# A change to a kernel

A Trainium2 kernel in raw Bass. Each change is traced through the code before it is run; then its result is given, and at the end why.

## The inputs

From the reference program:

~~~python
kernel_name = 'mk_prb_d1_jaxref_r8_3b02d2'
~~~

The reference program's inputs, by name, type and shape:

~~~text
L0_attn_hidden_states: float32 [2, 512, 512]
L0_attn_in_proj_w: float32 [18560, 512]
L0_attn_conv_w: float32 [10240, 1, 4]
L0_attn_conv_b: float32 [10240]
L0_attn_dt_bias: float32 [128]
L0_attn_A_log: float32 [128]
L0_attn_D: float32 [128]
L0_attn_norm_weight: float32 [8192]
L0_attn_out_proj_w: float32 [512, 8192]
L0_ffn_W: float32 [512, 512]
L0_ffn_b: float32 [512]
L0_ffn_A: float32 [8, 512, 16]
L0_ffn_B: float32 [8, 16, 512]
L0_ffn_p_scores: float32 [8]
~~~

## The kernel

This version passes the check below. Parts that the changes do not touch are left out, as marked.

~~~python
from contextlib import ExitStack
import concourse.bass as bass
from concourse import mybir
F32 = mybir.dt.float32
F32R = mybir.dt.float32r
BF16 = mybir.dt.bfloat16
ALU = mybir.AluOpType
ACT = mybir.ActivationFunctionType
AX_X = mybir.AxisListType.X
P = 128
BATCH = 2
SEQ = 512
T = BATCH * SEQ
HID = 512
KT = HID // P
HEADS = 128
HD = 64
NS = 128
G = 8
INTER = HEADS * HD
TAPS = 4
CH = 128
NC = SEQ // CH
TC = T // CH
TILES = INTER // P
RG = 8
KG = TILES // RG
# ... lines 28 to 34 left out
PAR_B, PAR_C = TILES, TILES + G
W_BIAS, W_D = TAPS, TAPS + 1
CREDIT = 2
def mm3(pe, out, a_hi, a_lo, b_hi, b_lo, first, last):
    pe.matmul(out, a_hi, b_hi, start=first, stop=False)
    pe.matmul(out, a_hi, b_lo, start=False, stop=False)
    return pe.matmul(out, a_lo, b_hi, start=False, stop=last)
def layer_kernel(nc, x, w_pairs, w_dt, params, dt_bias, a_log, norm_w, w_out,
# ... lines 43 to 46 left out
    with ExitStack() as top:
        sems = ExitStack()
        top.enter_context(sems)
        def sem(name):
            return sems.enter_context(nc.semaphore(name))
        def alloc(stack):
            def sb(name, shape, dt=F32):
                return stack.enter_context(nc.sbuf_tensor(name, shape, dt))
# ... lines 55 to 57 left out
        ffn_stored, pieces_stored = sem("ffn_stored"), sem("pieces_stored")
        gated_stored = [sem(f"gated_stored{b}") for b in range(BATCH)]
        sb, _ = alloc(top)
        x_hi = sb("x_hi", [P, KT, T], F32R)
        x_lo = sb("x_lo", [P, KT, T], F32R)
        cb = sb("cb", [P, BATCH, G, NC, CH])
        yg = sb("yg", [P, BATCH, SEQ])
        nw = sb("nw", [P, TILES])
        nw_now = sb("nw_now", [P, 2, KG])
# ... lines 67 to 72 stand in the diff
        s4 = {n: sem("b4_" + n) for n in ("hi", "sq", "lo", "red", "sum_full", "ms", "root", "rs", "out_full", "added",
                                          "o_hi", "o_lo", "nw")}
        o_loaded = [sem(f"o_loaded{half}") for half in range(BATCH)]
        nw_loaded, first_loaded = sem("nw_loaded"), sem("first_loaded")
        LEND = 16
        def at4(n):
            return n + (1 + LEND)
# ... lines 80 to 82 left out
        with ExitStack() as front:
            sb, _ = alloc(front)
            ident = sb("ident", [P, P])
            tri = sb("tri", [P, P])
            par = sb("par", [P, TILES + 2 * G, 8])
# ... lines 88 to 97 left out
            bank = pb("bank", [P, 8, SEQ])
            proj_bank = bank[:, 0:2]
# ... lines 100 to 112 left out
            def project(pe, bank, slot, z, b):
                toks = slice(b * SEQ, (b + 1) * SEQ)
                for k in range(KT):
                    last = mm3(pe, bank, w_hi[:, slot, z, k], w_lo[:, slot, z, k],
                               x_hi[:, k, toks], x_lo[:, k, toks], k == 0, k == KT - 1)
                return last
            with ExitStack() as one:
# ... lines 120 to 127 left out
                after = sb("after", [P, P])
                ones = sb("ones", [P, P])
                wd = sb("wd", [P, KT, HEADS])
                wd_hi = sb("wd_hi", [P, KT, HEADS], F32R)
                wd_lo = sb("wd_lo", [P, KT, HEADS], F32R)
# ... lines 133 to 136 left out
                fa_hi = sb("fa_hi", [P, KT, EXPERTS * RANK], F32R)
                fa_lo = sb("fa_lo", [P, KT, EXPERTS * RANK], F32R)
                fb = sb("fb", [EXPERTS * RANK, HID])
                fp = sb("fp", [EXPERTS * RANK, 1])
                bias = sb("bias", [P, HID])
                ut = sb("ut", [P, T])
                junk = sb("junk", [P, HID])
# ... lines 144 to 150 stand in the diff
                x_loaded = [sem(f"x_loaded{i}") for i in range(4)]
                dtw_loaded, ffn_loaded = sem("dtw_loaded"), sem("ffn_loaded")
                masks = sem("masks")
# ... lines 154 to 159 stand in the diff
                dve1, mag_done, dt_done, a_done = sem("dve1"), sem("mag_done"), sem("dt_done"), sem("a_done")
                cst_full, cs_full, dec_full, whole_full = sem("cst_full"), sem("cs_full"), sem("dec_full"), sem("whole_full")
                decays, pieces_done, zx_done = sem("decays"), sem("pieces_done"), sem("zx_done")
# ... lines 163 to 165 left out
                def _(sp):
                    xv = x.rearrange("(c p) d -> p c d", p=P)
# ... lines 168 to 174 stand in the diff
                    sp.dma_start(fb[:], f_bm).then_inc(ffn_loaded, 16)
                    sp.dma_start(fp[:], f_p).then_inc(ffn_loaded, 16)
                    sp.dma_start(bias[:], f_b.partition_broadcast(P)).then_inc(ffn_loaded, 16)
                    sp.dma_start(par[:], params).then_inc(ffn_loaded, 16)
                    load_pair(sp, 0)
                    load_pair(sp, 1)
                    for c in range(TC):
                        sp.wait_ge(ffn_ready, c + 1)
                        sp.dma_start(ffn_dram[c * CH:(c + 1) * CH], m_sb[:, c]).then_inc(ffn_stored, 16)
# ... lines 184 to 217 left out
                def _(act):
# ... lines 219 to 226 left out
                    act.wait_ge(dtw_loaded, 48)
                    act.activation(wd_hi[:], wd[:], ACT.Copy).then_inc(hi1, 1)
# ... lines 229 to 232 left out
                    act.activation(fw_hi[:], fw[:], ACT.Copy).then_inc(hi1, 1)
                    act.activation(fa_hi[:], fa[:], ACT.Copy).then_inc(hi1, 1)
# ... lines 235 to 240 stand in the diff
                    act.wait_ge(mag_done, 1)
                    act.activation(mag, mag, ACT.Exp, scale=-1.0).then_inc(mag_done, 1)
                    for i in range(2):
                        act.wait_ge(u_full, i + 1)
                        act.activation(ut[:, bass.ts(i, SEQ)], bank[:, 2 + i], ACT.Copy, scale=fp[:]).then_inc(u_ready, 1)
                    for c in range(TC):
                        act.wait_ge(m_full, c + 1)
                        act.activation(m_sb[:, c], bank[:, 6 + c % 2], ACT.Copy).then_inc(m_done, 1)
# ... lines 249 to 267 left out
                def _(dve):
# ... lines 269 to 278 left out
                    def normalize(half):
# ... lines 280 to 292 left out
                        link(dve.scalar_tensor_tensor(ln[:, 2, four], ln[:, 3, four], 1.5, ln[:, 2, four], ALU.add, ALU.mult))
# ... lines 294 to 297 left out
                    normalize(1)
                    x_low(1)
# ... lines 300 to 310 stand in the diff
                    link(dve.reciprocal(sq, ratio))
                    z_out(0)
# ... lines 313 to 340 left out
                    for c in range(TC):
                        dve.wait_ge(zx_done, c + 1)
                        dve.scalar_tensor_tensor(m_sb[:, c], m_sb[:, c], gam[:, 0, c:c + 1], xt[:, c],
                                                 ALU.mult, ALU.add).then_inc(ffn_ready, 1)
                @block.tensor
                def _(pe):
                    pe.wait_ge(masks, 7)
                    for i in range(8):
                        k, half = i % KT, i // KT
                        pe.wait_ge(xn_ready, 4 * half + 4)
                        for c in range(4):
# ... lines 352 to 364 stand in the diff
                        for k in range(KT):
# ... lines 366 to 371 stand in the diff
                            pe.wait_ge(z_done, c - 1)
                            pe.wait_ge(m_done, c - 1)
                        for k in range(KT):
                            last = mm3(pe, bank[:, 4 + c % 2], x_hi[:, k, tok], x_lo[:, k, tok], fw_hi[:, k], fw_lo[:, k],
                                       k == 0, k == KT - 1)
                        last.then_inc(z_full, 1)
                        pe.wait_ge(u_ready, 1 + c // NC)
                        pe.matmul(bank[:, 6 + c % 2], ut[:, tok], fb[:], start=True, stop=True).then_inc(m_full, 1)
                    pe.wait_ge(dt_done, 1)
                    for c in range(TC):
                        last = pe.matmul(bank[:, c // NC, bass.ts(c % NC, HEADS)], after[:], dtr[:, c], start=True, stop=True)
                    last.then_inc(dec_full, 1)
                    pe.wait_ge(u_ready, 2)
                    for b in range(BATCH):
                        last = pe.matmul(bank[:, 2 + b], ones[:], dtr[:, NC * b:NC * (b + 1)], start=True, stop=True)
                    last.then_inc(whole_full, 1)
                    pe.wait_ge(z_done, TC)
                    for c in range(TC):
                        last = pe.matmul(bank[:, 4 + c // NC, bass.ts(c % NC, CH)], dtr[:, c], tri[:], start=True, stop=True)
                    last.then_inc(cst_full, 1)
                    pe.wait_ge(m_done, TC)
                    for c in range(TC):
                        last = pe.matmul(bank[:, 6 + c // NC, bass.ts(c % NC, HEADS)], tri[:], dtr[:, c], start=True, stop=True)
                    last.then_inc(cs_full, 1)
                    pe.wait_ge(ring["lo"], 1)
                    for f in range(4):
                        pe.wait_ge(decays, f + 1)
                        project(pe, bank[:, f], 0, f // 2, f % 2).then_inc(filled2, 1)
                bb.close()
# ... lines 401 to 411 stand in the diff
                sp.dma_start(seg_l[6:9, slot], rows.rearrange("h j n -> j h n")).then_inc(seg_loaded[slot], 16)
            def tap_first(act, dst, bank, now, done):
                act.activation(dst, bank, ACT.Identity, scale=now[:, TAPS - 1:TAPS],
                               bias=now[:, W_BIAS:W_BIAS + 1]).then_inc(done, 1)
            def taps_rest(dve, dst, bank, now, taps, before):
                for back in range(1, TAPS):
                    if back > 1:
                        dve.wait_ge(taps, before + back - 1)
# ... lines 420 to 425 stand in the diff
                par_now = sb("par_now2", [P, 2, 2, 8])
# ... lines 427 to 433 stand in the diff
                    with eng.Fori(0, G // 2 - 1) as r:
                        for k in range(2):
                            one_group(r * 2 + k, k)
                    for k in range(2):
                        one_group(G - 2 + k, k)
# ... lines 439 to 446 left out
                def _(pe):
# ... lines 448 to 455 left out
                    def products(g, k):
# ... lines 457 to 459 left out
                        for b in range(BATCH):
                            for c in range(NC - 1):
                                last = pe.transpose(turn_bank[:, b, bass.ts(c, CH)], bc[:, k, 1, bass.ts(NC * b + c, CH)], ident[:])
                            last.then_inc(turned, 1)
                        if not isinstance(g, int) or g >= 1:
                            pe.wait_ge(cb_read, g)
                        for c in range(TC):
                            last = pe.matmul(cb_bank[:, c // NC, bass.ts(c % NC, CH)], bc[:, k, 1, bass.ts(c, CH)],
                                             bc[:, k, 0, bass.ts(c, CH)], start=True, stop=True)
                        last.then_inc(cb_full, 1)
                    def one(g, k):
# ... lines 471 to 476 stand in the diff
                        one(r * 2 + 2, 0)
                    pe.wait_ge(ring["lo"], G + 1)
                    for b in range(BATCH):
# ... lines 480 to 485 stand in the diff
                        for f in range(4):
                            z, b = f // 2, f % 2
                            dst = bc[:, k, z, bass.ts(b, SEQ)]
                            act.wait_ge(filled2, g * 4 + f + 1)
                            if f == 0 and (not isinstance(g, int) or g >= 2):
# ... lines 491 to 497 stand in the diff
                                    split_hi(act, g + 1, 1 - k)
# ... lines 499 to 501 left out
                    def silu(g, k, f):
# ... lines 503 to 508 stand in the diff
                        convs(r * 2 + 2, 0)
# ... lines 510 to 515 stand in the diff
                        for f in range(4):
                            z, b = f // 2, f % 2
                            dve.wait_ge(tap0, g * 4 + f + 1)
                            taps_rest(dve, bc[:, k, z, bass.ts(b, SEQ)], fill_bank[f], par_now[:, k, z], taps,
                                      (g * 4 + f) * (TAPS - 1))
                    def keep(g, k):
                        for b in range(BATCH):
                            dve.wait_ge(turned, g * 2 + b + 1)
                            dve.tensor_scalar(b_tok[:, b, :, bass.ds(g, 1), :].rearrange("p c g n -> p c (g n)"),
                                              turn_bank[:, b, 0:(NC - 1) * CH].rearrange("p (c n) -> p c n", n=NS),
                                              1.0, None, ALU.mult).then_inc(turned_read, 1)
                        dve.wait_ge(cb_full, g + 1)
                        dve.tensor_tensor(cb[:, :, bass.ds(g, 1)].rearrange("p b g c l -> p b (g c) l"),
                                          cb_bank[:].rearrange("p b (c l) -> p b c l", l=CH),
                                          tri[:].rearrange("p (b c l) -> p b c l", b=1, c=1).to_broadcast([P, BATCH, NC, CH]),
                                          ALU.mult).then_inc(cb_read, 1)
# ... lines 532 to 537 stand in the diff
                    dve.wait_ge(pieces_stored, 16)
                    keep(0, 0)
# ... lines 540 to 551 stand in the diff
                        split_lo(pool, g + 2, k)
                        if not isinstance(g, int) or g + 2 < G:
                            pool.wait_ge(taps, (g * 4 + 4) * (TAPS - 1))
                            take(g + 2, k)
                        pool.wait_ge(act_done, g * 4 + 2)
# ... lines 557 to 584 stand in the diff
                            tile(r * BODY + q, q, True, True)
# ... lines 586 to 588 left out
                head = lambda a, t: a[:, :, bass.ds(t * 2, 2)].rearrange("p c (h o) -> p c h o", o=1)
# ... lines 590 to 593 left out
                def _(sp):
# ... lines 595 to 597 left out
                    def tile(t, q, more, more2):
# ... lines 599 to 606 left out
                        for half in range(BATCH):
                            if isinstance(t, int) and t == TILES - BODY + HALF:
                                sp.dma_start(o_half[half], w_out[0, :, half * HALF:(half + 1) * HALF]).then_inc(o_loaded[half], 16)
                            if more and not more2:
                                sp.dma_start(g_first[half], gated_dram[0:KG, :, bass.ts(half, CH)].rearrange("k p n -> p k n")).then_inc(first_loaded, 16)
# ... lines 612 to 618 stand in the diff
                                pe.wait_ge(ring["lo"], t + (G + 1))
                            if z == 0:
                                pe.wait_ge(s["gate_ready"], at("gate_ready", t * 2 + (b - 2)))
                            else:
                                pe.wait_ge(s["taps"], at("taps", t * 2 + b))
                        toks = slice(b * SEQ, (b + 1) * SEQ)
                        for k in ks:
                            last = mm3(pe, proj_bank[:, b], w_hi[:, slot, z, k], w_lo[:, slot, z, k],
                                       x_hi[:, k, toks], x_lo[:, k, toks], k == 0, k == KT - 1)
                        if ks[-1] == KT - 1:
                            last.then_inc(s["filled"] if z == 0 else gate_filled, 1)
                    def turn_hs(t, q, b):
# ... lines 631 to 633 left out
                        for c in range(NC):
                            last = pe.transpose(turn_bank[:, c], hs[:, q % 2, b, bass.ts(c, CH)], ident[:])
                        last.then_inc(s["hs_turned"], 1)
                    def segs(t, q, b):
# ... lines 638 to 641 left out
                        for c in range(NC):
                            last = pe.matmul(seg_bank[:, c], seg_s[:, q % 2, bass.ts(NC * b + c, CH)],
                                             seg_l[:, q % 2, :, bass.ts(NC * b + c, CH)], start=True, stop=True)
                        last.then_inc(s["seg_full"], 1)
                    def states(t, q, b):
# ... lines 647 to 649 left out
                        for c in range(NC - 1):
                            last = pe.matmul(state_bank[:, c], b_tok[:, b, c, q], xw[:, b, c], start=True, stop=True)
                        last.then_inc(s["states_full"], 1)
                    def diag(t, q, b):
# ... lines 654 to 657 left out
                        for c in range(NC):
                            for h in range(2):
                                last = pe.matmul(diag_bank[bass.ts(h, HD), c], xd[:, b, c, bass.ts(h, HD)],
                                                 em[:, b, h, c], start=True, stop=True)
                        last.then_inc(s["diag_full"], 1)
                    def off(t, q, b):
                        u = t * 2 + b
                        pe.wait_ge(s["prev_steps"], at("prev_steps", u))
                        pe.wait_ge(s["y_added"], at("y_added", u - 1))
                        for c in range(NC - 1):
                            last = pe.matmul(off_bank[:, c], c_ch[:, q, b, c], prev[:, b, c], start=True, stop=True)
                        last.then_inc(s["off_full"], 1)
                    def turn_y(t, q, b):
                        u = t * 2 + b
                        pe.wait_ge(s["y_ready"], at("y_ready", u))
                        for c in range(NC - 1):
# ... lines 674 to 681 stand in the diff
                        turn_hs(t, q, 1)
# ... lines 683 to 690 left out
                    def tile(t, q, more, more2):
# ... lines 692 to 707 left out
                        fill(t + 1, slot, 1, 1, range(2))
                        off(t, q, 1)
                        fill(t + 1, slot, 1, 1, range(2, KT))
                        turn_y(t, q, 1)
# ... lines 712 to 722 stand in the diff
                        act.wait_ge(s["diag_full"], at("diag_full", u - 2))
                        act.activation(seg_bank[:], seg_bank[:], ACT.Abs).then_inc(s["abs_done"], 1)
                        act.wait_ge(s["abs_done"], at("abs_done", u))
                        act.activation(em[:, b].rearrange("p h c l -> p c h l"), seg_bank[:], ACT.Exp, scale=-1.0).then_inc(s["exp_done"], 1)
                    def first_state(t, b):
                        u = t * 2 + b
# ... lines 729 to 744 stand in the diff
                        if more:
# ... lines 746 to 749 left out
                        if more2:
                            act.wait_ge(gate_filled, t * 2 + 2)
# ... lines 752 to 762 stand in the diff
                        u = t * 2 + 2 + b
# ... lines 764 to 770 stand in the diff
                        act.activation(gate[:, nxt, b], proj_bank[:, b], ACT.Silu).then_inc(s["gate_ready"], 1)
                    rounds(act, tile)
                    lend4(act, "o_hi")
                    act.wait_ge(s4["nw"], at4(0))
                    for half in range(BATCH):
                        act.wait_ge(o_loaded[half], 16)
                    act.wait_ge(gate_filled, 2 * TILES)
                    for i in range(KG):
# ... lines 779 to 789 stand in the diff
                        dve.wait_ge(s["diag_full"], at("diag_full", u - 2))
                        dve.wait_ge(s["xw_ready"], at("xw_ready", u - 2))
                        dve.tensor_tensor(by_head(xd[:, b]), by_head(turn_bank[:]),
                                          head(dt[:, NC * b:NC * (b + 1)], t).to_broadcast([P, NC, 2, HD]),
                                          ALU.mult).then_inc(s["xd_ready"], 1)
                    def mix(t, q, b):
                        u = t * 2 + b
                        dve.wait_ge(s["exp_done"], at("exp_done", u))
# ... lines 798 to 811 left out
                    def join(t, b):
                        u = t * 2 + b
                        dve.wait_ge(s["off_full"], at("off_full", u))
                        dve.wait_ge(s["y_turned"], at("y_turned", u - 2))
                        dve.tensor_tensor(by_head(y[:, b]), by_head(off_bank[:, 0:NC - 1]),
                                          head(from_start[:, b], t).to_broadcast([P, NC - 1, 2, HD]),
                                          ALU.mult).then_inc(s["y_ready"], 1)
                    def skip(t, q, b):
                        u = t * 2 + b
# ... lines 821 to 827 stand in the diff
                        u = t * 2 + b
                        dve.wait_ge(s["y_turned"], at("y_turned", u))
                        dve.wait_ge(s["skip_added"], at("skip_added", u))
                        dve.tensor_tensor(yg[:, b, CH:], yg[:, b, CH:], off_bank[:, 0:NC - 1].rearrange("p c l -> p (c l)"),
                                          ALU.add).then_inc(s["y_added"], 1)
                    def lows(tiles):
                        for i in tiles:
                            dve.wait_ge(s4["o_hi"], at4(i))
                            dve.scalar_tensor_tensor(o_lo0[:, i], o_raw[i], nw_now[:, 0, i:i + 1],
                                                     o_hi0[:, i].bitcast(F32), ALU.mult, ALU.subtract).then_inc(s4["o_lo"], 1)
# ... lines 838 to 845 stand in the diff
                        scale_hs(t, 1)
# ... lines 847 to 851 left out
                        lows(range(0, 1))
                        add(t, 0)
                        skip(t, q, 1)
                        lows(range(1, 2))
# ... lines 856 to 874 stand in the diff
                        join(t, 1)
                        add(t, 1)
                    rounds(dve, tile)
                @block.gpsimd
                def _(pool):
                    lend(pool, "xw_ready", "gated")
                    def decay(t, b):
                        u = t * 2 + b
                        pool.wait_ge(s["xd_ready"], at("xd_ready", u))
                        pool.wait_ge(s["states_full"], at("states_full", u - 2))
# ... lines 885 to 887 left out
                    def gating(t, q, b):
                        u = t * 2 + b
# ... lines 890 to 902 stand in the diff
                            split_lo(pool, t + (G + 2), q % 2)
# ... lines 904 to 907 left out
        with ExitStack() as four:
# ... lines 909 to 917 left out
            o_lo = [o_lo0, sb("o_lo1", [P, KG, HID], F32R)]
# ... lines 919 to 1006 left out
            def _(dve):
# ... lines 1008 to 1030 left out
                def weights_lo(j, k, i):
                    dve.wait_ge(s4["o_hi"], at4(j * KG + i))
                    dve.scalar_tensor_tensor(o_lo[k][:, i], o_raw[i], nw_now[:, k, i:i + 1],
                                             o_hi[k][:, i].bitcast(F32), ALU.mult, ALU.subtract).then_inc(s4["o_lo"], 1)
                def take(j, k):
                    dve.tensor_scalar(nw_now[:, k], nw[:, bass.ds(j * KG, KG)], 1.0, None, ALU.mult).then_inc(s4["nw"], 1)
                def group(j, k):
                    if not isinstance(j, int) or j + 1 < RG:
                        take(j + 1, 1 - k)
                    for c in range(TC):
                        n = j * TC + c
                        dve.wait_ge(s4["hi"], at4(n))
                        dve.tensor_tensor(g_lo[:, c % GB], chunk(n, c),
                                          g_hi[:, c % GB].bitcast(F32), ALU.subtract).then_inc(s4["lo"], 1)
# ... lines 1045 to 1050 stand in the diff
                            finish(n - 2, (c - 2) % TC)
                        if not isinstance(j, int) or j + 1 < RG:
                            for i in duty(j, c):
                                weights_lo(j + 1, 1 - k, i)
# ... lines 1055 to 1058 left out
            @block.tensor
            def _(pe):
# ... lines 1061 to 1067 stand in the diff
                        pe.wait_ge(s4["added"], at4(n - OB))
                        for i in range(KG):
                            if i == KG // 2:
# ... lines 1071 to 1076 stand in the diff
                groups(pe, group)
            bb.close()
def kernel(L0_attn_hidden_states, L0_attn_in_proj_w, L0_attn_conv_w, L0_attn_conv_b, L0_attn_dt_bias, L0_attn_A_log,
           L0_attn_D, L0_attn_norm_weight, L0_attn_out_proj_w, L0_ffn_W, L0_ffn_b, L0_ffn_A, L0_ffn_B, L0_ffn_p_scores):
    import numpy as np
# ... lines 1082 to 1086 left out
    def paired(a, width):
        return a.reshape(RG, 2, G, width, -1).transpose(0, 2, 1, 3, 4).reshape(a.shape)
# ... lines 1089 to 1100 left out
    table[:INTER] = paired(table[:INTER], HD)
    params = table.reshape(-1, P, 8).transpose(1, 0, 2)
    norm_w = paired(np.asarray(L0_attn_norm_weight), HD).reshape(TILES, P).T
    w_out = paired(np.asarray(L0_attn_out_proj_w).T, HD).reshape(RG, KG, P, HID).transpose(0, 2, 1, 3)
    arrays = {
        "x": x,
# ... lines 1107 to 1113 stand in the diff
        "f_w": np.asarray(L0_ffn_W).reshape(HID, KT, P).transpose(2, 1, 0),
        "f_b": np.asarray(L0_ffn_b),
        "f_a": np.asarray(L0_ffn_A).transpose(1, 0, 2).reshape(KT, P, EXPERTS * RANK).transpose(1, 0, 2),
        "f_bm": np.asarray(L0_ffn_B).reshape(EXPERTS * RANK, HID),
        "f_p": np.repeat(np.asarray(L0_ffn_p_scores), RANK).reshape(EXPERTS * RANK, 1),
# ... lines 1119 to 1126 left out
~~~

## The check

Each version is built for the chip and then run in the instruction-level simulator with its race detector on. The run must end, and the outputs must be finite and agree with the reference within bounds. A version can fail by a data race, a semaphore race, a deadlock, NaN or inf, wrong values, a read of memory that it has not written, or a refusal by the build. The simulator fills memory that was never written with NaN and refuses most reads of bytes that still belong to an earlier tile.

## Change 1, to the kernel above

~~~diff
--- before.py
+++ after.py
@@ -67,6 +67,7 @@
         HALF = KG // BATCH
         o_half = [cb[:, b, 0:HALF].rearrange("p g c l -> p g (c l)") for b in range(BATCH)]
         o_raw = [o_half[i // HALF][:, i % HALF] for i in range(KG)]
+        LATE = KG // 2 + 1
         g_first = [cb[:, b, HALF:HALF + 2].rearrange("p g c l -> p (g c) l") for b in range(BATCH)]
         o_hi0 = x_hi[:].rearrange("p k t -> p (k t)").rearrange("p (i n) -> p i n", n=HID)
         o_lo0 = x_lo[:].rearrange("p k t -> p (k t)").rearrange("p (i n) -> p i n", n=HID)
@@ -144,7 +145,7 @@
                 norms = sb("norms", [P, 2, TC])
                 norm_r = sb("norm_r", [P, 2, TC])
                 gam = sb("gam", [P, 2, TC])
-                dtb = sb("dtb", [P, HEADS])
+                dtb = sb("dtb", [HEADS, 1])
                 alg = sb("alg", [P, HEADS])
                 dtr = sb("dtr", [P, TC, HEADS])
                 mag, ratio, sq, ser = [xn[:, 2 * i:2 * i + 2].rearrange("p a (c h) -> p (a c) h", h=HEADS) for i in range(4)]
@@ -154,6 +155,8 @@
                 st, ln_ready, ln_root = sem("st"), sem("ln_ready"), sem("ln_root")
                 xn_ready, xt_full, xh_done, xl_done = sem("xn_ready"), sem("x_turned"), sem("xh_done"), sem("xl_done")
                 hi1, lo1 = sem("hi1"), sem("lo1")
+                dtb_added, dt_turned = sem("dtb_added"), sem("dt_turned")
+                dt_by_head = dt[:].rearrange("p c h -> p (c h)")
                 dt_full, u_full, u_ready, z_full, m_full = sem("dt_full"), sem("u_full"), sem("u_ready"), sem("z_full"), sem("m_full")
                 z_done, zsq, msq, m_done = sem("z_done"), sem("zsq"), sem("msq"), sem("m_done")
                 roots, ffn_ready = sem("roots"), sem("ffn_ready")
@@ -168,7 +171,7 @@
                     for i in range(4):
                         sp.dma_start(xt[:, 2 * i:2 * i + 2], xv[:, 2 * i:2 * i + 2]).then_inc(x_loaded[i], 16)
                     sp.dma_start(wd[:], w_dt).then_inc(dtw_loaded, 16)
-                    sp.dma_start(dtb[:], dt_bias.partition_broadcast(P)).then_inc(dtw_loaded, 16)
+                    sp.dma_start(dtb[:], dt_bias).then_inc(dtw_loaded, 16)
                     sp.dma_start(alg[:], a_log.partition_broadcast(P)).then_inc(dtw_loaded, 16)
                     sp.dma_start(fw[:], f_w).then_inc(ffn_loaded, 16)
                     sp.dma_start(fa[:], f_a).then_inc(ffn_loaded, 16)
@@ -235,6 +238,9 @@
                     x_high(range(4, 8))
                     for w in range(2):
                         split_hi(act, w, w)
+                    for b in range(BATCH):
+                        act.wait_ge(dt_full, b + 1)
+                        act.activation(dt_by_head[:, bass.ts(b, SEQ)], bank[:, b], ACT.Identity, bias=dtb[:]).then_inc(dtb_added, 1)
                     act.activation(alg[:], alg[:], ACT.Exp).then_inc(a_done, 1)
                     act.wait_ge(dve1, 1)
                     act.activation(mag, dtr[:], ACT.Abs).then_inc(mag_done, 1)
@@ -300,11 +306,9 @@
                     def z_out(c):
                         dve.wait_ge(z_full, c + 1)
                         dve.tensor_tensor(z_sb[:, c], bank[:, 4 + c % 2], bias[:], ALU.add).then_inc(z_done, 1)
-                    dve.wait_ge(dt_full, 1)
-                    dve.wait_ge(dtw_loaded, 48)
+                    dve.wait_ge(dt_turned, 1)
                     every = lambda a: a[:].rearrange("p (c h) -> p c h", c=1).to_broadcast([P, TC, HEADS])
-                    dve.tensor_tensor(dtr[:], bank[:, 0:2].rearrange("p b (c h) -> p (b c) h", h=HEADS),
-                                      every(dtb), ALU.add).then_inc(dve1, 1)
+                    dve.tensor_copy(dtr[:], bank[:, 0:2].rearrange("p b (c h) -> p (b c) h", h=HEADS)).then_inc(dve1, 1)
                     dve.wait_ge(dve1, 1)
                     dve.wait_ge(mag_done, 2)
                     link(dve.tensor_scalar(ratio, mag, 2.0, None, ALU.add))
@@ -352,13 +356,13 @@
                             last = pe.transpose(bank[:, i, bass.ts(c, CH)], xn[:, 4 * half + c, bass.ts(k, P)], ident[:])
                         last.then_inc(xt_full, 1)
                     pe.wait_ge(lo1, 1)
-                    for c in range(TC):
-                        tok = bass.ts(c, CH)
-                        pe.wait_ge(xl_done, 4 if c < NC else 8)
+                    for b in range(BATCH):
+                        toks = bass.ts(b, SEQ)
+                        pe.wait_ge(xl_done, KT * (b + 1))
                         for k in range(KT):
-                            last = mm3(pe, bank[:, c // NC, bass.ts(c % NC, HEADS)], x_hi[:, k, tok], x_lo[:, k, tok],
-                                       wd_hi[:, k], wd_lo[:, k], k == 0, k == KT - 1)
-                    last.then_inc(dt_full, 1)
+                            last = mm3(pe, bank[:, b], wd_hi[:, k], wd_lo[:, k], x_hi[:, k, toks], x_lo[:, k, toks],
+                                       k == 0, k == KT - 1)
+                        last.then_inc(dt_full, 1)
                     pe.wait_ge(lo1, 3)
                     for i in range(2):
                         tok = bass.ts(i, SEQ)
@@ -366,6 +370,10 @@
                             last = mm3(pe, bank[:, 2 + i], fa_hi[:, k], fa_lo[:, k], x_hi[:, k, tok], x_lo[:, k, tok],
                                        k == 0, k == KT - 1)
                         last.then_inc(u_full, 1)
+                    pe.wait_ge(dtb_added, 2)
+                    for c in range(TC):
+                        last = pe.transpose(bank[:, c // NC, bass.ts(c % NC, HEADS)], dt_by_head[:, bass.ts(c, CH)], ident[:])
+                    last.then_inc(dt_turned, 1)
                     for c in range(TC):
                         tok = bass.ts(c, CH)
                         if c >= 2:
@@ -401,11 +409,22 @@
             sb, _ = alloc(front)
             b_tok = sb("b_tok", [P, BATCH, NC - 1, G, NS])
             c_ch = sb("c_ch", [P, G, BATCH, NC - 1, CH])
+            hs = sb("hs", [P, 2, BATCH, SEQ])
+            gate = sb("gate", [P, 2, BATCH, SEQ])
+            PAR = 4
+            par_tile = sb("par_tile", [P, PAR, 8])
             names = ("tap0", "taps", "hs_ready", "gate_ready", "filled", "hs_turned", "xd_ready", "xw_ready",
                      "seg_full", "abs_done", "exp_done", "m_ready", "states_full", "prev0", "prev_steps", "diag_full",
                      "off_full", "y_ready", "y_turned", "skip_added", "y_added", "gated")
             s = {n: sem("b3_" + n) for n in names}
             seg_loaded = [sem(f"seg_loaded{i}") for i in range(2)]
+            gate_filled, par_ready = sem("b3_gate_filled"), sem("par_ready3")
+            STEPS = {"taps": TAPS - 1, "prev_steps": 4}
+            def at(name, u):
+                return (u + (1 + CREDIT)) * STEPS.get(name, 1)
+            def lend(eng, *owned):
+                for n in owned:
+                    eng.sem_inc(s[n], CREDIT * STEPS.get(n, 1))
             def segments(sp, t, slot):
                 rows = pieces_dram[bass.ds(t * 2, 2)]
                 sp.dma_start(seg_s[0:6, slot], rows.rearrange("h j n -> (h j) n")).then_inc(seg_loaded[slot], 16)
@@ -420,6 +439,16 @@
                     dve.scalar_tensor_tensor(dst[:, back:], bank[:, 0:SEQ - back],
                                              now[:, TAPS - 1 - back:TAPS - back], dst[:, back:],
                                              ALU.mult, ALU.add).then_inc(taps, 1)
+            def conv(dve, t, q, b):
+                u = t * 2 + b
+                dve.wait_ge(s["tap0"], at("tap0", u))
+                taps_rest(dve, hs[:, q % 2, b], proj_bank[:, b], par_tile[:, q % PAR], s["taps"], at("taps", u - 1))
+            def silu_hs(act, t, par_t, b):
+                u = t * 2 + b
+                act.wait_ge(s["taps"], at("taps", u))
+                act.activation(hs[:, par_t, b], hs[:, par_t, b], ACT.Silu).then_inc(s["hs_ready"], 1)
+            def take_tile(pool, t, q):
+                pool.tensor_copy(par_tile[:, q % PAR], par[:, bass.ds(t, 1)].rearrange("p a w -> p (a w)")).then_inc(par_ready, 1)
             with ExitStack() as two:
                 sb, _ = alloc(two)
                 bc = sb("bc", [P, 2, 2, T])
@@ -427,7 +456,7 @@
                 fill_bank = [bank[:, f] for f in range(4)]
                 turn_bank, cb_bank = bank[:, 4:6], bank[:, 6:8]
                 tap0, taps, act_done = sem("tap0_2"), sem("taps2"), sem("silu2")
-                turned, turned_read, cb_full, cb_read, c_kept, par_ready = sem("turned2"), sem("turned2_read"), sem("cb_full"), sem("cb_read"), sem("c_kept"), sem("par_ready2")
+                turned, turned_read, cb_full, cb_read, c_kept, bc_par_ready = sem("turned2"), sem("turned2_read"), sem("cb_full"), sem("cb_read"), sem("c_kept"), sem("bc_par_ready")
                 bb = ExitStack()
                 block = bb.enter_context(nc.Block())
                 def rounds(eng, one_group):
@@ -471,6 +500,7 @@
                         if not isinstance(g, int) or g < G - 1:
                             fills(g + 1, 1 - k)
                         products(g, k)
+                    lend(pe, "filled")
                     one(0, 0)
                     with pe.Fori(0, G // 2 - 1) as r:
                         one(r * 2 + 1, 1)
@@ -480,6 +510,9 @@
                         pe.wait_ge(taps, ((G - 1) * 4 + b + 1) * (TAPS - 1))
                         project(pe, proj_bank[:, b], G % 2, 0, b).then_inc(s["filled"], 1)
                     one(G - 1, 1)
+                    for b in range(BATCH):
+                        pe.wait_ge(s["taps"], at("taps", b))
+                        project(pe, proj_bank[:, b], G % 2, 1, b).then_inc(gate_filled, 1)
                 @block.scalar
                 def _(act):
                     def convs(g, k):
@@ -491,7 +524,7 @@
                                 act.wait_ge(cb_full, g - 1)
                                 act.wait_ge(c_kept, g - 1)
                             if f == 0:
-                                act.wait_ge(par_ready, g * 2 + 2)
+                                act.wait_ge(bc_par_ready, g * 2 + 2)
                             tap_first(act, dst, fill_bank[f], par_now[:, k, z], tap0)
                             if f == 0:
                                 if not isinstance(g, int) or g >= 1:
@@ -503,6 +536,7 @@
                         dst = bc[:, k, f // 2, bass.ts(f % 2, SEQ)]
                         act.wait_ge(taps, (g * 4 + f + 1) * (TAPS - 1))
                         act.activation(dst, dst, ACT.Silu).then_inc(act_done, 1)
+                    lend(act, "tap0", "hs_ready", "gate_ready")
                     convs(0, 0)
                     with act.Fori(0, G // 2 - 1) as r:
                         convs(r * 2 + 1, 1)
@@ -510,6 +544,15 @@
                     convs(G - 1, 1)
                     act.wait_ge(filled2, G * 4)
                     split_hi(act, G + 1, (G + 1) % 2)
+                    for b in range(BATCH):
+                        act.wait_ge(s["filled"], at("filled", b))
+                        act.wait_ge(par_ready, 1)
+                        tap_first(act, hs[:, 0, b], proj_bank[:, b], par_tile[:, 0], s["tap0"])
+                    for b in range(BATCH):
+                        silu_hs(act, 0, 0, b)
+                    for b in range(BATCH):
+                        act.wait_ge(gate_filled, b + 1)
+                        act.activation(gate[:, 0, b], proj_bank[:, b], ACT.Silu).then_inc(s["gate_ready"], 1)
                 @block.vector
                 def _(dve):
                     def one(g, k):
@@ -532,6 +575,7 @@
                     def both(g, k):
                         one(g + 1, 1 - k)
                         keep(g, k)
+                    lend(dve, "taps")
                     one(0, 0)
                     one(1, 1)
                     dve.wait_ge(ffn_stored, 16 * TC)
@@ -540,12 +584,14 @@
                     with dve.Fori(0, G // 2 - 1) as r:
                         both(r * 2 + 1, 1)
                         both(r * 2 + 2, 0)
+                    for b in range(BATCH):
+                        conv(dve, 0, 0, b)
                     keep(G - 1, 1)
                 @block.gpsimd
                 def _(pool):
                     def take(g, k):
                         for z in range(2):
-                            pool.tensor_copy(par_now[:, k, z], par[:, bass.ds((PAR_B if z else PAR_C) + g, 1)].rearrange("p a w -> p (a w)")).then_inc(par_ready, 1)
+                            pool.tensor_copy(par_now[:, k, z], par[:, bass.ds((PAR_B if z else PAR_C) + g, 1)].rearrange("p a w -> p (a w)")).then_inc(bc_par_ready, 1)
                     take(0, 0)
                     take(1, 1)
                     def one(g, k):
@@ -557,28 +603,19 @@
                         pool.tensor_copy(c_ch[:, bass.ds(g, 1)].rearrange("p g b c l -> p (g b) (c l)"),
                                          bc[:, k, 0].rearrange("p (b t) -> p b t", b=BATCH)[:, :, CH:]).then_inc(c_kept, 1)
                     rounds(pool, one)
+                    take_tile(pool, 0, 0)
+                    take_tile(pool, 1, 1)
                 bb.close()
             with ExitStack() as three:
-                PAR = 4
                 sb, _ = alloc(three)
-                hs = sb("hs", [P, 2, BATCH, SEQ])
-                gate = sb("gate", [P, 2, BATCH, SEQ])
                 xd = sb("xd", [P, BATCH, NC, P])
                 xw = sb("xw", [P, BATCH, NC - 1, P])
                 em = sb("em", [P, BATCH, 2, NC, CH])
                 y = sb("y", [P, BATCH, NC - 1, P])
                 prev = sb("prev", [P, BATCH, NC - 1, P])
                 warm = sb("warm", [P, 1])
-                par_now = sb("par_now3", [P, PAR, 8])
                 seg_bank = bank[:, 2:4].rearrange("p a (c h l) -> p (a c) h l", h=2, l=CH)
                 turn_bank, diag_bank, off_bank, state_bank = [bank[:, i].rearrange("p (c l) -> p c l", l=CH) for i in range(4, 8)]
-                gate_filled, par_ready = sem("b3_gate_filled"), sem("par_ready3")
-                STEPS = {"taps": TAPS - 1, "prev_steps": 4}
-                def at(name, u):
-                    return (u + (1 + CREDIT)) * STEPS.get(name, 1)
-                def lend(eng, *owned):
-                    for n in owned:
-                        eng.sem_inc(s[n], CREDIT * STEPS.get(n, 1))
                 def rounds(eng, tile):
                     with eng.Fori(0, ROUNDS - 1) as r:
                         for q in range(BODY):
@@ -612,7 +649,7 @@
                     rounds(sp, tile)
                 @block.tensor
                 def _(pe):
-                    lend(pe, "filled", "hs_turned", "seg_full", "states_full", "diag_full", "off_full", "y_turned")
+                    lend(pe, "hs_turned", "seg_full", "states_full", "diag_full", "off_full", "y_turned")
                     def fill(t, slot, z, b, ks=range(KT)):
                         if ks[0] == 0:
                             if z == 0 and b == 0:
@@ -674,8 +711,6 @@
                             last = pe.transpose(off_bank[:, c], y[:, b, c], ident[:])
                         last.then_inc(s["y_turned"], 1)
                     segs(0, 0, 0)
-                    for b in range(BATCH):
-                        fill(0, 0, 1, b)
                     def last_tile(t, q):
                         turn_hs(t, q, 0)
                         segs(t, q, 1)
@@ -712,11 +747,7 @@
                     rounds(pe, tile)
                 @block.scalar
                 def _(act):
-                    lend(act, "tap0", "hs_ready", "gate_ready", "abs_done", "exp_done", "prev0")
-                    def silu_hs(t, par_t, b):
-                        u = t * 2 + b
-                        act.wait_ge(s["taps"], at("taps", u))
-                        act.activation(hs[:, par_t, b], hs[:, par_t, b], ACT.Silu).then_inc(s["hs_ready"], 1)
+                    lend(act, "abs_done", "exp_done", "prev0")
                     def exps(t, b):
                         u = t * 2 + b
                         act.wait_ge(s["seg_full"], at("seg_full", u))
@@ -729,16 +760,7 @@
                         act.wait_ge(s["states_full"], at("states_full", u))
                         act.wait_ge(s["off_full"], at("off_full", u - 2))
                         act.activation(prev[:, b, 0], state_bank[:, 0], ACT.Copy).then_inc(s["prev0"], 1)
-                    for b in range(BATCH):
-                        act.wait_ge(s["filled"], at("filled", b))
-                        act.wait_ge(par_ready, 1)
-                        tap_first(act, hs[:, 0, b], proj_bank[:, b], par_now[:, 0], s["tap0"])
                     exps(0, 0)
-                    for b in range(BATCH):
-                        silu_hs(0, 0, b)
-                    for b in range(BATCH):
-                        act.wait_ge(gate_filled, b + 1)
-                        act.activation(gate[:, 0, b], proj_bank[:, b], ACT.Silu).then_inc(s["gate_ready"], 1)
                     def tile(t, q, more, more2):
                         nxt = (q + 1) % 2
                         exps(t, 1)
@@ -752,11 +774,11 @@
                             split_hi(act, t + (G + 2), q % 2)
                         if more:
                             tap_next(t, q, 1)
-                            silu_hs(t + 1, nxt, 0)
+                            silu_hs(act, t + 1, nxt, 0)
                             silu_gate_next(t, nxt, 0)
                         first_state(t, 1)
                         if more:
-                            silu_hs(t + 1, nxt, 1)
+                            silu_hs(act, t + 1, nxt, 1)
                             silu_gate_next(t, nxt, 1)
                             act.activation(warm[:], ident[:, 0:1], ACT.Exp)
                     def tap_next(t, q, b):
@@ -764,7 +786,7 @@
                         act.wait_ge(s["filled"], at("filled", u))
                         act.wait_ge(s["skip_added"], at("skip_added", t * 2 - 2 + b))
                         act.wait_ge(par_ready, t + 2)
-                        tap_first(act, hs[:, (q + 1) % 2, b], proj_bank[:, b], par_now[:, (q + 1) % PAR], s["tap0"])
+                        tap_first(act, hs[:, (q + 1) % 2, b], proj_bank[:, b], par_tile[:, (q + 1) % PAR], s["tap0"])
                     def silu_gate_next(t, nxt, b):
                         act.wait_ge(gate_filled, t * 2 + (3 + b))
                         act.wait_ge(s["gated"], at("gated", t * 2 - 2 + b))
@@ -779,11 +801,7 @@
                         act.activation(o_hi0[:, i], o_raw[i], ACT.Copy, scale=nw_now[:, 0, i:i + 1]).then_inc(s4["o_hi"], 1)
                 @block.vector
                 def _(dve):
-                    lend(dve, "taps", "xd_ready", "m_ready", "prev_steps", "y_ready", "skip_added", "y_added")
-                    def conv(t, q, b):
-                        u = t * 2 + b
-                        dve.wait_ge(s["tap0"], at("tap0", u))
-                        taps_rest(dve, hs[:, q % 2, b], proj_bank[:, b], par_now[:, q % PAR], s["taps"], at("taps", u - 1))
+                    lend(dve, "xd_ready", "m_ready", "prev_steps", "y_ready", "skip_added", "y_added")
                     def scale_hs(t, b):
                         u = t * 2 + b
                         dve.wait_ge(s["hs_turned"], at("hs_turned", u))
@@ -821,7 +839,7 @@
                         dve.wait_ge(s["diag_full"], at("diag_full", u))
                         dve.wait_ge(gated_stored[b], (t + 1) * 16)
                         dve.scalar_tensor_tensor(yg[:, b], hs[:, q % 2, b],
-                                                 par_now[:, q % PAR, W_D:W_D + 1],
+                                                 par_tile[:, q % PAR, W_D:W_D + 1],
                                                  diag_bank[:].rearrange("p c l -> p (c l)"),
                                                  ALU.mult, ALU.add).then_inc(s["skip_added"], 1)
                     def add(t, b):
@@ -838,8 +856,6 @@
                     lend4(dve, "o_lo", "nw")
                     dve.wait_ge(nw_loaded, 16)
                     dve.tensor_scalar(nw_now[:, 0], nw[:, 0:KG], 1.0, None, ALU.mult).then_inc(s4["nw"], 1)
-                    for b in range(BATCH):
-                        conv(0, 0, b)
                     mix(0, 0, 0)
                     def last_tile(t, q):
                         scale_hs(t, 0)
@@ -856,19 +872,19 @@
                         join(t, 1)
                         lows(range(2, 3))
                         add(t, 1)
-                        lows(range(3, KG))
+                        lows(range(3, LATE))
                     def tile(t, q, more, more2):
                         if not more:
                             return last_tile(t, q)
                         scale_hs(t, 0)
                         mix(t, q, 1)
                         carry(t, 0)
-                        conv(t + 1, q + 1, 0)
+                        conv(dve, t + 1, q + 1, 0)
                         scale_hs(t, 1)
                         mix(t + 1, (q + 1) % BODY, 0)
                         join(t, 0)
                         skip(t, q, 0)
-                        conv(t + 1, q + 1, 1)
+                        conv(dve, t + 1, q + 1, 1)
                         add(t, 0)
                         carry(t, 1)
                         skip(t, q, 1)
@@ -890,13 +906,9 @@
                         pool.wait_ge(s["y_added"], at("y_added", u))
                         pool.wait_ge(s["gate_ready"], at("gate_ready", u))
                         pool.tensor_tensor(yg[:, b], yg[:, b], gate[:, q % 2, b], ALU.mult).then_inc(s["gated"], 1)
-                    def take(t, q):
-                        pool.tensor_copy(par_now[:, q % PAR], par[:, bass.ds(t, 1)].rearrange("p a w -> p (a w)")).then_inc(par_ready, 1)
-                    take(0, 0)
-                    take(1, 1)
                     def tile(t, q, more, more2):
                         if more2:
-                            take(t + 2, q + 2)
+                            take_tile(pool, t + 2, q + 2)
                         decay(t, 0)
                         decay(t, 1)
                         if more2:
@@ -1045,6 +1057,9 @@
                         dve.wait_ge(s4["sq"], at4(n))
                         dve.wait_ge(s4["sum_full"], at4(n - 2))
                         dve.tensor_reduce(g_red[:, c % 2], g_sq[:, c % 2].rearrange("p k l -> p l k"), AX_X, ALU.add).then_inc(s4["red"], 1)
+                        if isinstance(n, int) and n == 0:
+                            for i in range(LATE, KG):
+                                weights_lo(0, 0, i)
                         if not isinstance(n, int) or n >= 1:
                             mean(n - 1, (c - 1) % TC)
                         if not isinstance(n, int) or n >= 2:
@@ -1061,7 +1076,8 @@
                 lend4(pe, "sum_full", "out_full")
                 pe.wait_ge(ready4, 1)
                 def group(j, k):
-                    pe.wait_ge(s4["o_lo"], at4(j * KG + (KG - 1)))
+                    first = isinstance(j, int) and j == 0
+                    pe.wait_ge(s4["o_lo"], at4(LATE - 1 if first else j * KG + (KG - 1)))
                     for c in range(TC):
                         n = j * TC + c
                         pe.wait_ge(s4["lo"], at4(n))
@@ -1071,6 +1087,8 @@
                                 pe.wait_ge(s4["red"], at4(n))
                                 pe.wait_ge(s4["ms"], at4(n - 2))
                                 pe.matmul(sum_bank[:, c % 2, 0:2], g_red[:, c % 2], one_col[:], start=True, stop=True).then_inc(s4["sum_full"], 1)
+                            if first and c == 0 and i >= LATE:
+                                pe.wait_ge(s4["o_lo"], at4(i))
                             last = mm3(pe, out_bank[:, c % OB], g_hi[:, c % GB, i], g_lo[:, c % GB, i],
                                        o_hi[k][:, i], o_lo[k][:, i], i == 0, i == KG - 1)
                         last.then_inc(s4["out_full"], 1)
@@ -1107,7 +1125,7 @@
         "w_pairs": pairs,
         "w_dt": w_dt,
         "params": params,
-        "dt_bias": paired(np.asarray(L0_attn_dt_bias), 1),
+        "dt_bias": paired(np.asarray(L0_attn_dt_bias), 1).reshape(HEADS, 1),
         "a_log": paired(np.asarray(L0_attn_A_log), 1),
         "norm_w": norm_w,
         "w_out": w_out,
~~~

### Trace

1. Hunks, in order.
- `LATE = KG // 2 + 1` = 5 (KG = 64 // 8 = 8).
- `dtb` becomes [HEADS, 1]. New semaphores are `dtb_added` and `dt_turned`, with the view `dt_by_head` of `dt`. The dt_bias DMA has no broadcast now.
- Act adds the bias from banks 0,1 into `dt`. DVE waits `dt_turned` and copies to `dtr`.
- PE computes dt head-major, one 512-column bank per batch, and transposes it back after the u matmuls.
- `hs`, `gate`, `par_tile`, `gate_filled`, `par_ready`, `at`, `lend`, `conv`, `silu_hs` and `take_tile` move to front. The phase 2 semaphore is renamed `bc_par_ready`.
- Tile 0's tap, conv, silu, gate projection and gate silu move into phase 2, with the lends of `filled`, `taps`, `tap0`, `hs_ready` and `gate_ready`.
- `lows(3, LATE)` stays in phase 3. Weights 5..7 move to phase 4 at n = 0, and PE waits by stages.
- Host: dt_bias is reshaped to (128, 1).

2. dt matmul. `mm3(pe, bank[:, b], wd_hi[:, k], wd_lo[:, k], x_hi[:, k, toks], ...)` has a [128, 128] stationary operand and a [128, 512] moving one, so the output is [heads, 512] = 2 KiB, one bank. Each group opens with start at k = 0 and owns its bank. Banks 0,1 earlier held x transposes; `xl_done` KT*(b+1) gives 4 and 8, as the old code did per half. Operands and bank reuse are sound.

3. Is the bias ready when Act reads it? Act passed `act.wait_ge(dtw_loaded, 48)` earlier, and the three DMAs still sum to 48. A [128,1] bias is legal. Act waits `dt_full` b+1, reads bank b and writes half b of `dt`, while PE moves on to bank 1 and then banks 2,3. No shared bank is in flight.

4. Transpose back. PE waits `dtb_added` 2, so both banks are read and `dt` is written, then writes 8 blocks of 128 columns into `bank[:, c // NC, ...]`. Input is [head, token], output [token, head], which matches `dtr[:, c]`. `ident` is covered by `masks` 7. DVE's read waits `dt_turned`, posted by the last transpose; the Trainium skill's TensorE page says matmuls complete in program order. A later write of softplus into `dt` follows DVE's own wait on `dt_turned`, so the PE reads are over.

5. Can the new detour close a cycle? `dt_turned` now sits behind the u matmuls, which need `lo1` 3 and Act's earlier copies of fw and fa. Act is blocked on `dt_full`, which PE posts before u. Act's u evacuation sits behind `mag_done`, hence `dve1`, hence `dt_turned`; PE waits on `u_ready` only after the transposes. The increments of `lo1` are in left-out lines; they depend on `hi1`, posted by Act before this point. No cycle shows.

6. DVE dropped `dtw_loaded` 48. `dtb` is no longer read there. `alg` is processed by Act, which has its own wait and posts `a_done`. The lost wait protected only the removed operand and things Act now orders.

7. Semaphore counts in phase 2. `lend(pe, "filled")` gives 2, and the two projections bring 3 and 4; `at("filled", 0)` = 3 and `at("filled", 1)` = 4. `taps`: lent 6, conv b = 0 waits inside from at(-1) = 6, ends at 9 = at(0); b = 1 ends at 12. `tap0`: 2 lent, then 3 and 4. `gate_ready` ends at 4 = at(1). Each lend is on the engine that later increments, and those names are removed from phase 3's lends. Nothing is lent twice.

8. Order at the end of phase 2. PE: projections into banks 0,1, `one(7,1)`, then gates after `s["taps"]` at(b). DVE: one(7), keep(6), conv, conv, keep(7). Act: convs(7), split_hi(9), taps (`par_ready` 1), silus, gates. Pool: one(7), then `take_tile`. PE's products(7) need cb_read 7 from keep(6), which precedes conv. Pool one(7) needs act_done 30, from convs(7), and split_hi(9), both ahead of Act's wait on `par_ready`. keep(7) needs products(7), which do not need conv. Every wait points backwards.

9. Banks and slots. Taps use banks 0,1; keep(7) uses 4..7, so no collision. The gate projection uses slot G % 2 = 0, z = 1, the weights the old `fill(0, 0, 1, b)` used; ring lo G+1 was awaited by PE already. Slot 0 is refilled in phase 3 behind `act.wait_ge(gate_filled, t * 2 + 2)` = 2, which both gate projections meet. Phase 3's fill of tile 1 waits gate_ready at(b), so bank b is free.

10. Names. `take` now increments `bc_par_ready` and `convs` waits it; `take_tile` increments front's `par_ready`, no longer rebound. `tap_next` waits t + 2: two early takes plus one per tile meet it. `conv` and `silu_hs` calls are all changed to the new signatures, and `skip` reads `par_tile`.

11. Space. hs and gate are 8 KiB each, par_tile 128 bytes. Phase 3's total is unchanged. Phase 2 carries bc at 16 KiB where phase 3 carries xd, xw, em, y, prev at 4+3+8+3+3 = 21 KiB, so phase 2 stays below phase 3.

12. Does the shift expose an old DMA source? DVE waits `ffn_stored` and `pieces_stored` only before keep(0,0), while Act writes `bc` for groups 0 and 1 before that. bc moves up about 16 KiB, onto other phase 1 buffers. If `m_sb` or the pieces lay there, a store could still be reading. Their allocations are left out, so this cannot be settled. hs and par_tile themselves are written after group 7, whose taps follow those DVE waits.

13. Phase 4 staging. o_lo after phase 3: 16 + 5 = 21 = at4(4), PE's first wait. For c = 0, i = 5..7 PE waits 22..24, which `weights_lo(0, 0, i)` posts. DVE issues them after reduce n = 0, which needs only lent `sum_full`; PE's sum matmul at i = 4 needs that reduce. No cycle. `isinstance(n, int)` requires a peeled first group; the existing `n >= 1` guard of mean and `n >= 2` of finish only make sense with one.

14. Operands 5..7 in phase 4: o_raw in `cb`, `nw_now[:, 0]` (take(1, 1) writes slot 1), `o_hi` awaited at4(i). The reload of o_raw for group 1 is left out; whether it waits on `o_lo` is not visible. Total by group 1: 32 = at4(15), consistent.

15. No printed line yields a fault. The riskiest new access is the gate projection into banks 0,1, closed by `pe.wait_ge(s["taps"], at("taps", b))`. The residual risk is a race from the moved bc or the o_raw reload, both in unseen lines. The forecast is a pass.

Verdict before the run: it passes the check (chance of passing: 73 in 100).

### Result

The version passed the check.

## Why change 1 passed

A near version read memory that it had not written, or went out of bounds:

~~~text
RuntimeError: Attempt to read data for sbuf tensor par_tile (id: 56) accessed memory that's potentially conflicting with
  - fw_lo (line 54, 
~~~

From that version to this one:

~~~diff
--- before.py
+++ after.py
@@ -457,5 +457,5 @@
                 turn_bank, cb_bank = bank[:, 4:6], bank[:, 6:8]
                 tap0, taps, act_done = sem("tap0_2"), sem("taps2"), sem("silu2")
-                turned, turned_read, cb_full, cb_read, c_kept, par_ready = sem("turned2"), sem("turned2_read"), sem("cb_full"), sem("cb_read"), sem("c_kept"), sem("par_ready2")
+                turned, turned_read, cb_full, cb_read, c_kept, bc_par_ready = sem("turned2"), sem("turned2_read"), sem("cb_full"), sem("cb_read"), sem("c_kept"), sem("bc_par_ready")
                 bb = ExitStack()
                 block = bb.enter_context(nc.Block())
@@ -525,5 +525,5 @@
                                 act.wait_ge(c_kept, g - 1)
                             if f == 0:
-                                act.wait_ge(par_ready, g * 2 + 2)
+                                act.wait_ge(bc_par_ready, g * 2 + 2)
                             tap_first(act, dst, fill_bank[f], par_now[:, k, z], tap0)
                             if f == 0:
@@ -592,5 +592,5 @@
                     def take(g, k):
                         for z in range(2):
-                            pool.tensor_copy(par_now[:, k, z], par[:, bass.ds((PAR_B if z else PAR_C) + g, 1)].rearrange("p a w -> p (a w)")).then_inc(par_ready, 1)
+                            pool.tensor_copy(par_now[:, k, z], par[:, bass.ds((PAR_B if z else PAR_C) + g, 1)].rearrange("p a w -> p (a w)")).then_inc(bc_par_ready, 1)
                     take(0, 0)
                     take(1, 1)
~~~

The easiest break was a name collision over `par_ready`. The change makes it in front as `sem("par_ready3")`, and `take_tile` and Act's `act.wait_ge(par_ready, 1)` look it up when called in phase 2.

In the near version, phase 2 rebinds that name with `sem("par_ready2")`, and its `take` increments that semaphore twice per group. Act's `convs(7)` waits `g * 2 + 2` = 16 on it, so the later wait for 1 was already met by takes that write `par_now`, not `par_tile`. Pool runs `take_tile(pool, 0, 0)` only after `rounds(pool, one)`, unordered with Act. `tap_first` could thus read `par_tile` unwritten. The message reports such a read, over bytes of phase 1's `fw_lo`; it names no reader, so Act's tap is the likely one.

The passing version renames the phase 2 semaphore at its creation, in Act's wait and in Pool's increment. Front's `par_ready` then starts at 0, and only `take_tile` increments it, so a wait for 1 means tile 0's parameters are in place.

The rule, that a wait orders a read only if an increment that shows the write complete is needed to meet it, comes from the code; the message shows its breach.

The trace in hindsight. Step 10 decided it: "`take_tile` increments front's `par_ready`, no longer rebound"; it did not work out what the rebinding would have done, 16 earlier increments meeting a wait for 1.

Step 13 is false in "which needs only lent `sum_full`": the reduce for n = 0 also waits `s4["sq"]` at at4(0) = 17, above the 16 that `LEND` gives, so one real square is needed. No cycle came of it.

Step 15 names the gate projection the riskiest access; the near run broke at `par_tile`.

Steps 5 (`lo1` increments), 12 (phase 1 allocations), 13 (the square) and 14 (`o_raw` reload) touch left-out lines. The pass settles the doubts of 12 and 14 for the simulator; the chip was not run.

To carry over. When a semaphore and the helpers using it move to an outer scope, check that no inner scope assigns the same name, and that each wait needs an increment that shows the write it guards complete.
